# A change to a kernel

A Trainium2 kernel in raw Bass. Each change is traced through the code before it is run; then its result is given, and at the end why.

## The inputs

The reference program's inputs, by name, type and shape:

~~~text
x: float32 [1, 4096, 512]
ctx_1024: float32 [1, 3202, 512]
g_xattn: float32 [1]
g_ffn: float32 [1]
L0_xattn_w_sim: float32 [1536]
L0_xattn_b_sim: float32 [1]
L0_xattn_W_qv: float32 [2048, 512]
L0_xattn_b_qv: float32 [512]
L0_ffn_w_router: float32 [512, 8]
L0_ffn_b_router: float32 [8]
L0_ffn_w1: float32 [8, 512, 2048]
L0_ffn_b1: float32 [8, 2048]
L0_ffn_w2: float32 [8, 2048, 512]
L0_ffn_b2: float32 [8, 512]
~~~

## The kernel

This version passes the check below. Parts that the changes do not touch are left out, as marked.

~~~python
from contextlib import ExitStack
import concourse.bass as bass
from concourse import mybir
ALU = mybir.AluOpType
ACT = mybir.ActivationFunctionType
F32 = mybir.dt.float32
F16 = mybir.dt.float16
I32 = mybir.dt.int32
U32 = mybir.dt.uint32
AX = mybir.AxisListType
RMAX = bass.bass_isa.ReduceOp.max
P = 128
TOP = 14
EXPONENT = 0x7F800000
TINY = 2.0 ** -100
LN_SCALE = 2.0 ** 10
P_SCALE = 2.0 ** 15
LN_EPS = 1e-5
EARLY = 30000
SMALL = 51700
NEVER = -1e30
class Steps:
    def __init__(self, eng, sem, call, per, start=0):
        self.eng, self.sem, self.per, self.n = eng, sem, per, 0
        self.base = call * per + start
    def step(self, instruction):
        instruction.then_inc(self.sem, 1)
        self.n += 1
        assert self.n <= self.per
    def wait(self):
        self.eng.wait_ge(self.sem, self.base + self.n)
    def link(self, instruction):
        self.step(instruction)
        self.wait()
def apart(eng, passed):
    eng.sem_inc(passed, 1)
def bcast(ap, n):
    return ap[:, None, :].broadcast_to([ap.shape[0], n, ap.shape[1]])
def spread(ap, n):
    return ap[:, :, None].broadcast_to([ap.shape[0], ap.shape[1], n])
def cutter(arena):
    off = [0]
    def take(shape, dtype, at=None):
        n = 1
        for s in shape:
            n *= s
        words = n * (2 if dtype == F16 else 4) // 4
        a = off[0] if at is None else at
        if at is None:
            off[0] += words
        assert a + words <= arena.shape[1], (a + words, arena.shape)
        v = arena[:, a:a + words]
        if dtype != F32:
            v = v.bitcast(dtype)
        names = "abcdef"[:len(shape)]
        if len(shape) > 1:
            v = v.rearrange(f"p ({' '.join(names)}) -> p {' '.join(names)}",
                            **{names[i]: shape[i] for i in range(1, len(shape))})
        return v
    return take, off
class ExpertWeights:
    CH = 8
    SK = 6
    def __init__(self, nc, st, arena, at, w1, b1, w2):
        def sem(name):
            return st.enter_context(nc.semaphore(name))
# ... lines 67 to 69 left out
        take, _ = cutter(arena[:, at:])
# ... lines 71 to 75 left out
        self.wp2, self.s1, self.s2, self.inv1, self.inv2, self.hb, self.hp2, self.sh = (
            take([1], F32) for _ in range(8))
# ... lines 78 to 84 left out
    def load(self, sp, e, second):
        D, F, KF = self.D, self.F, self.KF
# ... lines 87 to 99 left out
    def max_part(self, dve, u, c):
        dve.wait_ge(self.raw_loaded[c], 16 * (u + 1))
        n = self.KD * self.F // 4
        s = Steps(dve, self.mx_step, u, 5)
        s.n = c
        s.step(dve.tensor_reduce(self.mw4[:, c:c + 1], self.raw[:, c * n:(c + 1) * n], AX.X, ALU.max,
                                 apply_absolute_value=True))
        if c == 3:
            s.wait()
            s.step(dve.tensor_reduce(self.mw, self.mw4, AX.X, ALU.max))
    def scales(self, dve, u, second):
        s = Steps(dve, self.s_step, u, self.SK)
# ... lines 112 to 114 left out
        s.link(dve.tensor_scalar(wp2.bitcast(I32), mw.bitcast(I32), EXPONENT, None, ALU.bitwise_and))
        if second:
            s.step(dve.tensor_scalar(self.s2.bitcast(I32), wp2.bitcast(I32), -1, float((254 + TOP) << 23),
                                     ALU.mult, ALU.add))
            s.link(dve.tensor_scalar(self.inv2, wp2, hp2[:, 0:1], 2.0 ** (-2 * TOP), ALU.mult, ALU.mult))
            s.n += 2
            dve.sem_inc(self.s_step, 2)
        else:
            s.step(dve.tensor_scalar(self.s1.bitcast(I32), wp2.bitcast(I32), -1, float((254 + TOP) << 23),
                                     ALU.mult, ALU.add))
            s.link(dve.scalar_tensor_tensor(out=hb, in0=mw, scalar=float(self.D), in1=self.mb, op0=ALU.mult,
                                            op1=ALU.add))
            s.link(dve.tensor_scalar(hp2.bitcast(I32), hb.bitcast(I32), EXPONENT, None, ALU.bitwise_and))
            dve.tensor_scalar(self.inv1, wp2, 2.0 ** -TOP / LN_SCALE, None, ALU.mult)
            s.link(dve.tensor_scalar(self.sh.bitcast(I32), hp2.bitcast(I32), -1, float((254 + TOP) << 23),
                                     ALU.mult, ALU.add))
# ... lines 131 to 145 left out
class MergeOperands:
    def __init__(self, nc, st, arena, at, NB, w_qv, b_qv, g_x, g_f, w_r, b_r, hc):
        def sem(name):
            return st.enter_context(nc.semaphore(name))
# ... lines 150 to 154 left out
        take, off = cutter(arena)
# ... lines 156 to 164 left out
        take, _ = cutter(arena[:, at:])
# ... lines 166 to 168 left out
        self.u, self.up2, self.sig, self.rp2, self.rsc = (take([1], F32) for _ in range(5))
        self.sc3 = take([3], F32)
        self.cY, self.cR, self.tx, self.tf, self.rw = (take([1], F32) for _ in range(5))
# ... lines 172 to 206 left out
    def max_router(self, dve):
        dve.wait_ge(self.p_loaded, 80)
        dve.tensor_reduce(self.mx[:, 4:5], self.wr.rearrange("p k e -> p (k e)"), AX.X, ALU.max,
# ... lines 210 to 214 left out
    def scales(self, dve):
# ... lines 216 to 219 left out
        s = Steps(dve, self.prep, 0, 40)
        s.link(dve.scalar_tensor_tensor(out=t1[:, 0:1], in0=mx[:, 3:4], scalar=32.0, in1=mx[:, 0:1],
                                        op0=ALU.mult, op1=ALU.add))
        s.link(dve.tensor_scalar(t1[:, 0:1], t1[:, 0:1], 1 / LN_SCALE, TINY, ALU.mult, ALU.max))
        s.link(dve.scalar_tensor_tensor(out=t1[:, 1:2], in0=mx[:, 2:3], scalar=32.0, in1=mx[:, 1:2],
                                        op0=ALU.mult, op1=ALU.max))
        s.link(dve.scalar_tensor_tensor(out=u, in0=t1[:, 1:2], scalar=cinv, in1=t1[:, 0:1],
                                        op0=ALU.mult, op1=ALU.max))
        s.link(dve.tensor_scalar(up2.bitcast(I32), u.bitcast(I32), EXPONENT, None, ALU.bitwise_and))
        s.link(dve.tensor_scalar(sig.bitcast(I32), up2.bitcast(I32), -1, float((254 + TOP) << 23),
                                 ALU.mult, ALU.add))
# ... lines 231 to 234 left out
        s.link(dve.tensor_scalar(rp2.bitcast(I32), t1[:, 0:1].bitcast(I32), EXPONENT, None, ALU.bitwise_and))
        s.step(dve.tensor_scalar(self.cR, rp2, 2.0 ** -TOP / LN_SCALE, None, ALU.mult))
        s.link(dve.tensor_scalar(rsc.bitcast(I32), rp2.bitcast(I32), -1, float((254 + TOP) << 23),
                                 ALU.mult, ALU.add))
        s.link(dve.tensor_scalar(wrs[:, :, 0, :], wr, rsc[:, 0:1], None, ALU.mult))
        s.step(dve.scalar_tensor_tensor(out=wrs[:, :, 1, :], in0=wr, scalar=rsc[:, 0:1], in1=wrs[:, :, 0, :],
                                        op0=ALU.mult, op1=ALU.subtract))
        self.steps = s.n
    def fold_hc(self, dve):
        s = Steps(dve, self.prep, 0, 40)
# ... lines 245 to 248 left out
    def fold_part(self, dve, k):
        s = Steps(dve, self.prep, 0, 40)
# ... lines 251 to 253 left out
        s.step(dve.scalar_tensor_tensor(out=self.W[:, k, :], in0=self.W[:, 3 * self.KD + k, :],
                                        scalar=self.hcn[:, k:k + 1], in1=self.W[:, k, :], op0=ALU.mult,
                                        op1=ALU.add))
        self.steps = s.n
    def factors(self, dve):
        s = Steps(dve, self.prep, 0, 40)
        s.n = self.steps
        dve.wait_ge(self.t_done, 2)
        s.step(dve.tensor_scalar(self.cY, self.up2, self.tx[:, 0:1], 2.0 ** -TOP, ALU.mult, ALU.mult))
# ... lines 263 to 273 left out
            pe.wait_ge(self.w_lo, k + 1)
            for s, r in ((0, 0), (0, 1), (1, 0)):
                mm = pe.matmul(out[:, q, :], self.ft[0][:, k // self.KD, s, k % self.KD, q * P:(q + 1) * P],
                               self.Wt[:, k, r, :], start=(k + s + r == 0), stop=(k == self.FT - 1 and s == 1))
        mm.then_inc(self.y_done, 1)
    def low(self, dve, k):
        dve.wait_ge(self.w_hi, k + 1)
        dve.scalar_tensor_tensor(out=self.Wt[:, k, 1, :], in0=self.W[:, k, :],
                                 scalar=self.sc3[:, k // self.KD:k // self.KD + 1],
                                 in1=self.Wt[:, k, 0, :], op0=ALU.mult, op1=ALU.subtract).then_inc(self.w_lo, 1)
def attention(nc, st, ps, arena, cst, x, ctx, w_sim, b_sim, feats, rows, hc_out, mg):
    D = x.shape[1]
    KD = D // P
    NI, J = x.shape[0], ctx.shape[0]
    IB = 256
    NB = NI // IB
    QT = IB // P
    U = NI // P
    JT = -(-J // P)
    FT = mg.FT
    JR = J - (JT - 1) * P
    TC = 4
    CW = TC * P
    NC = -(-J // CW)
    TILES = [(TC * c, min(TC * c + TC, JT)) for c in range(NC)]
    COLS = [(CW * c, min(CW * c + CW, J)) for c in range(NC)]
    NPAIR = JT // 2
    LAST = NC - 1
    LAG = 3
    XR = 4
    BLANKS = 3
    BY_PE = list(range(2 * TC)) + [TC * c + TC - 1 for c in range(2, LAST)]
    assert TILES[LAST][1] - TILES[LAST][0] == 2 and JT == 2 * NPAIR
    take, off = cutter(arena)
    ctxT = take([2 * KD, JT * P], F16)
    qT = take([QT, 2 * KD, P], F16)
    qh = take([QT, 2, D], F16)
    eh = take([QT, 2, D], F16)
    w23b = take([2, D], F32)
    w1b = take([D], F32)
    row0 = take([D], F32)
    assert off[0] == mg.scores
    S = take([2, J + -J % 4], F32)
    assert off[0] >= mg.end
    at = off[0]
    ctxN = take([JT, 2, D], F16)
    raw = take([JT, D], F32, at + 4 * D)
    at = off[0]
    PT = take([LAST, 2 * TC, P], F16)
    junk = take([CW * TC], F16, at + 4 * D)
    PTl = take([3, P], F16)
    stage = take([2, 2, CW], F16)
    stl = take([3, P], F16)
    xs = take([XR, QT, D], F32)
    feat = take([2, 2, 2, D], F16)
    hq, ehs, tmp, acc = (take([D], F32) for _ in range(4))
    blank = take([rows.shape[1]], F32)
    wmx = take([2], F32)
    bound, qp2, qscale, qrow = (take([1], F32) for _ in range(4))
# ... lines 333 to 338 stand in the diff
    zero, bs = take([1], F32), take([1], F32)
    stats, mv, sd, rs = take([QT, 6], F32), take([QT, 2], F32), take([QT], F32), take([QT], F32)
    gtop, ngt, f, fw = (take([1], F32) for _ in range(4))
    lneps, warm = take([1], F32), take([1], F32)
    ident, identf, onesf = cst["ident"], cst["identf"], cst["onesf"]
    hc, wtot, cinv_g = hc_out["hc"], hc_out["wtot"], hc_out["ctx_inv"]
    rowbuf = (row0, hq)
# ... lines 346 to 351 stand in the diff
    def sem(name):
        return st.enter_context(nc.semaphore(name))
    made, tail_zero, tail_loaded, setup, eye = (sem(s) for s in ("made", "tail_zero", "tail_loaded", "setup", "eye"))
# ... lines 355 to 360 stand in the diff
    x_loaded, ln_step, ln_sd, ln_hi, e_out = (sem(s) for s in ("x_loaded", "ln_step", "ln_sd", "ln_hi", "e_out"))
    ew_made = sem("ew_made")
    row_step, row_hi, q0_done, q0_ready = (sem(s) for s in ("row_step", "row_high", "q0_done", "q0_ready"))
    q_turned = [sem(f"q_turned_{q}") for q in range(QT)]
    qk_done, scores_ready, max_done, m_step, exp_done, hi_done, p_ready, l_step, av_done = (
        sem(s) for s in ("qk_done", "scores_ready", "max_done", "m_step", "exp_done", "hi_done", "p_ready",
                         "l_step", "av_done"))
    pt_turned = [sem(f"pt_turned_{c}") for c in range(NC)]
    acc_step, f_hi, f_lo = (sem(s) for s in ("acc_step", "f_hi", "f_lo"))
    f_out = [sem(f"f_out_{v}") for v in range(2)]
    hc_step, hc_w, top_done, hc_all, f_ready, hc_done = (sem(s) for s in (
        "hc_step", "hc_w", "top_done", "hc_all", "f_ready", "hc_done"))
    rows_blank = sem("rows_blank")
    sp_passed, dve_passed = sem("sp_passed"), sem("dve_passed")
    mg.f_lo, mg.f_all = f_lo, 2 * U
    LK = 5 * QT + 2
    RK, MK, GK, HK = 3, 2, 4, 7
    COPIES = (0, 32, 64)
    UNIT0 = LAG + 2 * (LAST - LAG) + 1
    def slot(par, c):
        return S[:, par, COLS[c][0]:COLS[c][1]]
    def xrow(b, q):
        return xs[:, bass.ds(b % XR, 1), q, :].rearrange("p o d -> p (o d)")
    def sync(sp):
        def load_x(b):
            if not isinstance(b, int) or b:
                sp.wait_ge(x_loaded, 16 * b)
                apart(sp, sp_passed)
            sp.dma_start(xs[:, bass.ds(b % XR, 1)].rearrange("p o q d -> p (o q) d"),
                         x[bass.ds(b * IB, IB), :].rearrange("(q p) d -> p q d", p=P)).then_inc(x_loaded, 16)
        def load_ctx(c):
            a, z = TILES[c]
            z = min(z, JT - 1)
            sp.dma_start(raw[:, a:z, :], ctx[a * P:z * P, :].rearrange("(j p) d -> p j d", p=P))\
                .then_inc(ctx_loaded[c], 16)
        def turn_ctx(j):
            sp.wait_ge(c_lo, j // 2 + 1)
            sp.dma_start_transpose(ctxT[:, :, j * P:(j + 1) * P], ctxN[:, j].rearrange("p s d -> p (s d)"))\
                .then_inc(ct_turned[j // TC], 16)
        def turn_q(u, q):
            sp.wait_ge(row_step, RK * (u + 1))
            apart(sp, sp_passed)
            sp.wait_ge(qk_done, UNIT0 if isinstance(u, int) and u == 2 else NC * (u - 1))
            apart(sp, sp_passed)
            sp.dma_start_transpose(qT[:, q], qh[:, q].rearrange("p s d -> p (s d)")).then_inc(q_turned[q], 16)
        def turn_p(u, c):
            sp.wait_ge(p_ready, NC * u + c + 1)
            apart(sp, sp_passed)
            if not isinstance(u, int) or u:
                sp.wait_ge(av_done, NC * (u - 1) + c + 1)
                apart(sp, sp_passed)
            if c < LAST:
                sp.dma_start_transpose(PT[:, c], stage[:, c % 2].rearrange("p s j -> p (s j)"))\
                    .then_inc(pt_turned[c], 16)
            else:
                sp.dma_start_transpose(PTl, stl.rearrange("p n j -> p (n j)")).then_inc(pt_turned[c], 16)
        def store_e(b):
            sp.wait_ge(ln_step, LK * b + 4 * QT + 1)
            apart(sp, sp_passed)
# ... lines 420 to 504 left out
    def gpsimd(pool):
# ... lines 506 to 509 left out
        pool.memset(identf, 0.0).then_inc(made, 1)
        pool.memset(raw[:, JT - 1, :], 0.0).then_inc(tail_zero, 1)
        pool.wait_ge(made, 5)
        pool.affine_select(out=identf, in_=identf, compare_op=ALU.not_equal, fill=1.0, base=0,
# ... lines 514 to 519 left out
    def vector(dve):
        def norm_stats(b):
            s = Steps(dve, ln_step, b, LK)
# ... lines 523 to 525 left out
            s.wait()
            apart(dve, dve_passed)
            for q in range(QT):
                s.step(dve.bn_aggr(mv[:, q, :], stats[:, q, :]))
        def norm(b):
            s = Steps(dve, ln_step, b, LK)
            s.n = 2 * QT
            dve.wait_ge(ln_sd, b + 1)
            s.link(dve.reciprocal(rs, sd))
            for q in range(QT):
                s.step(dve.tensor_scalar(xrow(b, q), xrow(b, q), mv[:, q, 0:1], rs[:, q:q + 1],
                                         ALU.subtract, ALU.mult))
        def norm_lo(b):
            s = Steps(dve, ln_step, b, LK)
            s.n = 3 * QT + 1
            for q in range(QT):
                dve.wait_ge(ln_hi, QT * b + q + 1)
                s.step(dve.tensor_tensor(eh[:, q, 1, :], xrow(b, q), eh[:, q, 0, :], ALU.subtract))
        def norm_weight(b):
            s = Steps(dve, ln_step, b, LK)
            s.n = 4 * QT + 1
            for q in range(QT):
                if q:
                    s.wait()
                if isinstance(b, int):
                    s.step(dve.tensor_tensor_reduce(out=tmp, in0=xrow(b, q), in1=w1b, scale=1.0, scalar=0.0,
                                                    op0=ALU.mult, op1=ALU.add, accum_out=ewt[:, q:q + 1]))
                else:
                    dve.tensor_tensor(tmp, xrow(b, q), w1b, ALU.mult).then_inc(ew_made, 1)
                    dve.wait_ge(ew_made, QT * (b - 3) + q + 1)
                    s.step(dve.tensor_reduce(ewt[:, q:q + 1], tmp, AX.X, ALU.add))
            s.wait()
            s.step(dve.tensor_scalar(ew[:, bass.ds(b * QT, QT)], ewt, 1 / LN_SCALE, bs[:, 0:1], ALU.mult, ALU.add))
        def query_rows(u, b, q, row, at):
            s = Steps(dve, row_step, u, RK, at)
            if not isinstance(u, int) or u:
                s.wait()
            dve.wait_ge(ln_step, LK * b + 3 * QT + 1)
            s.link(dve.scalar_tensor_tensor(out=row, in0=xrow(b, q), scalar=qrow[:, 0:1], in1=w23b[:, 1, :],
                                            op0=ALU.mult, op1=ALU.mult))
            s.step(dve.scalar_tensor_tensor(out=row, in0=w23b[:, 0, :], scalar=qscale[:, 0:1], in1=row,
                                            op0=ALU.mult, op1=ALU.add))
        def query_lo(u, q, row):
            dve.wait_ge(row_hi, u + 1)
            dve.tensor_tensor(qh[:, q, 1, :], row, qh[:, q, 0, :], ALU.subtract).then_inc(row_step, 1)
        def chunk_scale(c):
            s = Steps(dve, g_step, c, GK)
            p2 = gp2[:, c:c + 1]
            dve.wait_ge(n_done, c + 1)
            s.link(dve.tensor_scalar(p2.bitcast(I32), psN[c % 2][:, c:c + 1].bitcast(I32), 0.5, float(127 << 22),
                                     ALU.mult, ALU.add))
            s.link(dve.tensor_scalar(p2.bitcast(I32), p2.bitcast(I32), EXPONENT, None, ALU.bitwise_and))
            s.step(dve.tensor_scalar(gscale[:, c:c + 1].bitcast(I32), p2.bitcast(I32), -1, float((254 + TOP) << 23),
                                     ALU.mult, ALU.add))
            s.step(dve.tensor_scalar(sinv[:, c:c + 1], p2, qp2[:, 0:1], 2.0 ** (-2 * TOP), ALU.mult, ALU.mult))
        def common_scale():
            s = Steps(dve, common, 0, 4)
            dve.wait_ge(g_step, GK * NC)
            s.link(dve.tensor_reduce(gmax, gp2, AX.X, ALU.max))
# ... lines 585 to 591 stand in the diff
                                     scalar=gscale[:, 2 * p // TC:2 * p // TC + 1],
                                     in1=ctxN[:, 2 * p:2 * p + 2, 0, :], op0=ALU.mult, op1=ALU.subtract)\
               .then_inc(c_lo, 1)
        def turned(n):
            j = BY_PE[n]
            dve.wait_ge(ct_done, n + 1)
            dve.tensor_copy(ctxT[:, :, j * P:(j + 1) * P], psT[n % 2]).then_inc(ct_out[n % 2], 1)
        def tail_low():
            low = slice(COPIES[1], COPIES[1] + JR)
            dve.wait_ge(ct_turned[LAST], 32)
            dve.tensor_copy(ctxN[low, JT - 1, 0, :], ctxN[low, JT - 1, 1, :]).then_inc(c_tail, 1)
        def chunk_max(n, par, c):
            dve.wait_ge(scores_ready, n + 1)
            dve.tensor_reduce(mxc[:, par, c:c + 1], slot(par, c), AX.X, ALU.max).then_inc(max_done, 1)
        def row_max(u, par, count):
            s = Steps(dve, m_step, u, MK)
            dve.wait_ge(max_done, count)
            s.link(dve.tensor_reduce(m[:, par:par + 1], mxc[:, par, :], AX.X, ALU.max))
            s.step(dve.tensor_scalar(neg[:, par:par + 1], m[:, par:par + 1], -1.0, None, ALU.mult))
        def low(u, par, c):
            dve.wait_ge(hi_done, NC * u + c + 1)
            p = slot(par, c)
            if c < LAST:
                dve.scalar_tensor_tensor(out=stage[:, c % 2, 1, :], in0=p, scalar=pscale[:, c:c + 1],
                                         in1=stage[:, c % 2, 0, :], op0=ALU.mult, op1=ALU.subtract)\
                   .then_inc(p_ready, 1)
            else:
                dve.scalar_tensor_tensor(out=stl[:, 1, :], in0=p[:, 0:P], scalar=pscale[:, c:c + 1],
                                         in1=stl[:, 0, :], op0=ALU.mult, op1=ALU.subtract)
                dve.scalar_tensor_tensor(out=stl[:, 2, COPIES[2]:COPIES[2] + JR], in0=p[:, P:P + JR],
                                         scalar=pscale[:, c:c + 1], in1=stl[:, 2, 0:JR], op0=ALU.mult,
                                         op1=ALU.subtract).then_inc(p_ready, 1)
        def row_sum(u, par):
            s = Steps(dve, l_step, u, 2)
            dve.wait_ge(exp_done, NC * (u + 1))
            s.link(dve.tensor_reduce(lt, ls[:, par, :], AX.X, ALU.add))
            s.step(dve.reciprocal(R[:, par:par + 1], lt))
        def pool_top(u, b, par):
            s = Steps(dve, hc_step, u, HK)
            if not isinstance(u, int) or u:
                s.wait()
            dve.wait_ge(ln_step, LK * (b + 1))
            s.link(dve.tensor_tensor(tz[:, 1:2], m[:, par:par + 1], ew[:, bass.ds(u, 1)], ALU.add))
            s.link(dve.tensor_tensor(new, tz[:, 0:1], tz[:, 1:2], ALU.max))
            s.step(dve.tensor_scalar(npool, new, -1.0, None, ALU.mult))
        def pool_rows(u, b, q):
            s = Steps(dve, hc_step, u, HK)
            s.n = 3
            dve.wait_ge(hc_w, u + 1)
            s.link(dve.tensor_scalar(tmp, xrow(b, q), rw[:, 1:2], None, ALU.mult))
            s.step(dve.scalar_tensor_tensor(out=acc, in0=acc, scalar=rw[:, 0:1], in1=tmp, op0=ALU.mult, op1=ALU.add))
            s.step(dve.scalar_tensor_tensor(out=wt, in0=wt, scalar=rw[:, 0:1], in1=rw[:, 1:2], op0=ALU.mult,
                                            op1=ALU.add))
            s.step(dve.tensor_copy(tz[:, 0:1], new))
        def outputs(u, b, q):
# ... lines 647 to 653 stand in the diff
            for n, v in enumerate((hq, ehs)):
                dve.wait_ge(f_hi, 2 * u + n + 1)
                dve.tensor_tensor(feat[:, q, n, 1, :], v, feat[:, q, n, 0, :], ALU.subtract).then_inc(f_lo, 1)
        def half(b, i, first=False, last=False, norms=True):
            u = 2 * b + i
            par, old = i, 1 - i
            ob = b if i else b - 1
            for c in range(NC):
                if not last:
                    chunk_max(NC * u + c, par, c)
                if not (last and i):
                    low(u - 1, old, c)
                if c == 0 and not (last and i):
                    pool_top(u - 1, ob, old)
                if c == 1 and not (first and not i):
                    outputs(u - 3, b - 1 if i else b + XR - 2, old)
                if c == 2:
                    if not (first and not i):
                        output_lows(u - 3, old)
                    if not (last and i):
                        pool_rows(u - 1, ob, old)
                if norms and not i:
                    if c == 2:
                        norm_stats(b + 1)
                    if c == 3:
                        norm(b + 1)
                    if c == 4:
                        norm_lo(b + 1)
                    if c == 5:
                        norm_weight(b + 1)
                if norms and i:
                    if c in (2, 4):
                        q = c // 2 - 1
                        query_rows(2 * b + 2 + q, b + 1, q, row0, 0)
                    if c in (3, 5):
                        q = c // 2 - 1
                        query_lo(2 * b + 2 + q, q, row0)
                if last and not i:
                    if c == 4:
                        total_top()
                    if c == 5:
                        total_weight()
                    if c == 6:
                        mg.max_router(dve)
                if last and i:
                    if c == 2:
                        total_rows()
                    if c == 3:
                        mg.scales(dve)
                        mg.fold_hc(dve)
                        for k in range(KD):
                            mg.fold_part(dve, k)
            if not (last and i):
                row_sum(u - 1, old)
            if not last:
                row_max(u, par, NC * (u + 1))
        def total_top():
            s = Steps(dve, hc_all, 0, 4)
            dve.wait_ge(top_done, 1)
            s.link(dve.tensor_reduce(gtop, psX, AX.X, ALU.max))
# ... lines 714 to 727 left out
        s = Steps(dve, setup, 0, 10)
        s.n = 3
        dve.wait_ge(w23_loaded, 16)
        s.link(dve.tensor_reduce(wmx, w23b, AX.X, ALU.max, apply_absolute_value=True))
        s.link(dve.scalar_tensor_tensor(out=bound, in0=wmx[:, 1:2], scalar=32.0, in1=wmx[:, 0:1],
                                        op0=ALU.mult, op1=ALU.add))
        s.link(dve.tensor_scalar(bound, bound, TINY, None, ALU.max))
        s.link(dve.tensor_scalar(qp2.bitcast(I32), bound.bitcast(I32), EXPONENT, None, ALU.bitwise_and))
        s.link(dve.tensor_scalar(qscale.bitcast(I32), qp2.bitcast(I32), -1, float((254 + TOP) << 23),
                                 ALU.mult, ALU.add))
        s.link(dve.tensor_scalar(qrow, qscale, 1 / LN_SCALE, None, ALU.mult))
        query_rows(0, 0, 0, rowbuf[0], 0)
        chunk_scale(0)
        query_rows(0, 0, 1, rowbuf[1], 2)
        query_lo(0, 0, rowbuf[0])
        split_low(0)
        query_lo(1, 1, rowbuf[1])
        dve.wait_ge(made, 6)
        dve.tensor_copy(ident, identf).then_inc(eye, 1)
        split_low(1)
        chunk_scale(1)
        dve.wait_ge(q0_done, 2)
        dve.tensor_copy(qT[:, 1], psT[1]).then_inc(q0_ready, 1)
        turned(1)
        split_low(2)
        turned(3)
        split_low(3)
        norm_lo(0)
        for t in range(NC):
            if t + 2 < NC:
                chunk_scale(t + 2)
            if t == 1:
                dve.wait_ge(w1_loaded, 32)
                norm_weight(0)
            if t == 2:
                norm_stats(1)
            if t == 3:
                norm(1)
            if t == 4:
                norm_lo(1)
            if t == 5:
                norm_weight(1)
                common_scale()
            if t == 0:
                turned(5)
                turned(7)
            elif 2 <= t + 1 < LAST:
                turned(2 * TC + t - 1)
            if t == 5:
                query_rows(2, 1, 0, row0, 0)
            chunk_max(t if t <= LAG else LAG + 2 * (t - LAG), 0, t)
            if t == LAST:
                row_max(0, 0, UNIT0)
            if t >= LAG:
                chunk_max(LAG + 2 * (t - LAG) + 1, 1, t - LAG)
            if t == 5:
                query_lo(2, 0, row0)
            for p in range(2 * t + 4, min(2 * t + 6, NPAIR)):
                split_low(p)
        query_rows(3, 1, 1, row0, 0)
        for c in range(NC):
            low(0, 0, c)
            if c + LAST - LAG + 1 < NC:
                chunk_max(UNIT0 + 1 + c, 1, c + LAST - LAG + 1)
# ... lines 792 to 797 stand in the diff
                pool_rows(0, 0, 0)
        row_sum(0, 0)
        half(1, 0, first=True)
        half(1, 1, first=True)
        with dve.Fori(2, NB - 1) as b:
            half(b, 0)
            half(b, 1)
        for i in range(2):
            half(NB - 1, i, norms=False)
        for i in range(2):
            half(NB, i, last=True, norms=False)
        for k in range(FT):
            mg.low(dve, k)
        mg.factors(dve)
        outputs(U - 1, NB - 1, 1)
        output_lows(U - 1, 1)
    def scalar(act):
        def squares(c):
            a, z = TILES[c]
            act.wait_ge(ctx_loaded[c], 16)
            if c == LAST:
                act.wait_ge(tail_loaded, 16 * len(COPIES))
            if c:
                act.wait_ge(c_sum, c)
            act.activation(junk[:, 0:(z - a) * D], raw[:, a:z, :].rearrange("p j d -> p (j d)"), ACT.Square,
                           accum_out=csum[:, c:c + 1]).then_inc(c_sum, 1)
        def split_high(p):
            act.wait_ge(g_step, GK * (2 * p // TC) + 3)
            if p >= 2:
                act.wait_ge(c_lo, p - 1)
            act.activation(ctxN[:, 2 * p:2 * p + 2, 0, :], raw[:, 2 * p:2 * p + 2, :], ACT.Identity,
                           bias=zero[:, 0:1], scale=gscale[:, 2 * p // TC:2 * p // TC + 1]).then_inc(c_hi, 1)
        def turned(n):
            j = BY_PE[n]
            act.wait_ge(ct_done, n + 1)
            act.copy(ctxT[:, :, j * P:(j + 1) * P], psT[n % 2]).then_inc(ct_out[n % 2], 1)
        def query_high(u, q, row, ready):
            act.wait_ge(row_step, ready)
            if not isinstance(u, int) or u >= 4:
                act.wait_ge(q_turned[q], 8 * (u - q) - 16)
            act.copy(qh[:, q, 0, :], row).then_inc(row_hi, 1)
        def norm_sd(b):
            act.wait_ge(ln_step, LK * b + 2 * QT)
            act.activation(sd, mv[:, :, 1], ACT.Sqrt, bias=lneps[:, 0:1], scale=1 / LN_SCALE ** 2)\
               .then_inc(ln_sd, 1)
        def norm_hi(b):
            if not isinstance(b, int) or b:
                act.wait_ge(e_out, 16 * b)
            for q in range(QT):
                act.wait_ge(ln_step, LK * b + 2 * QT + 2 + q)
                act.copy(eh[:, q, 0, :], xrow(b, q)).then_inc(ln_hi, 1)
        def scores(n, bank, par, c, freed=None):
            act.wait_ge(qk_done, n + 1)
            if freed is not None:
                act.wait_ge(p_ready, freed)
            w = COLS[c][1] - COLS[c][0]
            act.activation(slot(par, c), psS[bank][:, 0:w], ACT.Identity, bias=zero[:, 0:1],
                           scale=sinv[:, c:c + 1]).then_inc(scores_ready, 1)
        def probabilities(u, par, c):
            p = slot(par, c)
# ... lines 858 to 874 left out
            else:
                act.activation(stl[:, 0, :], p[:, 0:P], ACT.Identity, bias=zero[:, 0:1], scale=pscale[:, c:c + 1])
                to = stl[:, 2, 0:2 * 32].rearrange("p (r c) -> p r c", c=32)[:, :, 0:JR]
                act.activation(to, p[:, None, P:P + JR].broadcast_to([P, 2, JR]), ACT.Identity, bias=zero[:, 0:1],
# ... lines 879 to 882 left out
        def output_highs(u, q):
            for n, v in enumerate((hq, ehs)):
# ... lines 885 to 950 left out
        act.wait_ge(common, 4)
# ... lines 952 to 974 left out
    def tensor(pe):
        def sums(c):
            pe.wait_ge(c_sum, c + 1)
            if c >= 2:
                pe.wait_ge(g_step, GK * (c - 2) + 1)
            pe.matmul(psN[c % 2][:, c:c + 1], onesf, csum[:, c:c + 1], start=True, stop=True).then_inc(n_done, 1)
# ... lines 981 to 997 left out
        def products(u, q, c, first=False):
# ... lines 999 to 1002 left out
            for j in range(a, z):
                if j == JT - 1:
                    mm = pe.matmul(psO[q], PTl[:, 2, :], ctxN[:, j, 0, :], start=False, stop=True)
                    continue
                for s, r in ((0, 0), (0, 1), (1, 0)):
                    turned = PT[:, c, s * TC + j - a, :] if c < LAST else PTl[:, s, :]
                    mm = pe.matmul(psO[q], turned, ctxN[:, j, r, :], start=(j + s + r == 0), stop=False)
            mm.then_inc(av_done, 1)
        def half(b, i, first=False, last=False):
            u = 2 * b + i
            for c in range(NC):
                if not last:
                    if c == 0:
                        pe.wait_ge(q_turned[i], 16 * b)
                    pe.wait_ge(scores_ready, NC * u + c - 1)
                    scores(c % 4, i, c)
                if first and not i and c == LAST:
                    pe.wait_ge(c_tail, 1)
                products(u - 2, i, c, first)
                if last and not i and c == 4:
                    pe.wait_ge(hc_step, HK * U)
                    pe.wait_ge(scores_ready, NC * U)
                    pe.matmul(psX, tz[:, 0:1].broadcast_to([P, P]), identf, start=True, stop=True).then_inc(top_done, 1)
                if last and i and c == 0:
                    pe.wait_ge(hc_all, 3)
                    for k in range(KD):
                        pe.matmul(psH[:, k:k + 1], acc[:, k * P:(k + 1) * P], f, start=True, stop=True)
                    pe.matmul(psH[:, KD:KD + 1], onesf, fw, start=True, stop=True).then_inc(hc_done, 1)
        pe.wait_ge(made, 3)
        sums(0)
        pe.wait_ge(eye, 1)
        for q in range(QT):
            pe.wait_ge(row_step, 2 * QT + q + 1)
            for s in range(2):
                for k in range(KD):
                    mm = pe.transpose(psT[q][:, s * KD + k, :], qh[:, q, s, k * P:(k + 1) * P], ident)
            mm.then_inc(q0_done, 1)
        sums(1)
        pe.wait_ge(q0_ready, QT)
        for n in range(TC):
            turn(n)
        for t in range(NC):
            if t + 2 < NC:
                sums(t + 2)
            if t < 2:
                for v in range(2):
                    pe.wait_ge(ct_out[v], 2 * t + 2)
            else:
                if t < LAST:
                    n = 2 * TC + t - 2
                    pe.wait_ge(ct_out[n % 2], n // 2 + 1)
                pe.wait_ge(ct_turned[t], 16 * (3 if t < LAST else 2))
            n = t if t <= LAG else LAG + 2 * (t - LAG)
            if n >= 4:
                pe.wait_ge(scores_ready, n - 3)
            scores(n % 4, 0, t)
            if t == 0:
                for n in range(TC, 2 * TC):
                    turn(n)
            elif t + 1 < LAST:
                turn(2 * TC + t - 1)
            if t >= LAG:
# ... lines 1065 to 1070 stand in the diff
            scores(n % 4, 1, c)
        half(1, 0, first=True)
        half(1, 1, first=True)
        with pe.Fori(2, NB) as b:
            half(b, 0)
            half(b, 1)
        for i in range(2):
            half(NB, i, last=True)
        pe.wait_ge(scores_ready, NC * U)
        for q in range(QT):
            mg.merge(pe, q, psY_first)
        pe.wait_ge(acc_step, 2 * U)
    return sync, gpsimd, vector, scalar, tensor
def merge_and_route(nc, st, ps, arena, cst, x, feats, rows, x1_out, mg, ew):
    D = x.shape[1]
    KD = D // P
    NI = x.shape[0]
    IB = 256
    NB, QT = NI // IB, IB // P
    E = ew.E
    CAP = rows.shape[0] // E
    NS = E * CAP
    FT = mg.FT
    ROW = rows.shape[1]
    LAST = 3
    SPLITS = {2: (0, 1, 2), 3: (3, 4, 5), 4: (6, 7)}
    assert ew.CH == 8 and LAST == 3
    FAR = 8192.0
    take, _ = cutter(arena[:, mg.end:EARLY])
    Wt = mg.Wt
    ft, x2 = mg.ft, mg.x2
    xn = take([QT, D], F32)
    row = [take([QT, ROW], F32) for _ in range(2)]
    halves = [r.bitcast(F16) for r in row]
    xT = take([QT, 2, KD, P], F16)
    stats, mv, sd, rs = take([QT, 6], F32), take([QT, 2], F32), take([QT], F32), take([QT], F32)
    lneps = take([1], F32)
    iota8, tok = take([E], F32), take([NI // P], U32)
    lg, ex, gt = take([QT, E], F32), take([QT, E], F32), take([QT, E], F32)
    lm, lsum, lr = take([QT], F32), take([QT], F32), take([QT], F32)
    m8, ix = take([QT, 8], F32), take([QT, 8], U32)
    ixf = take([2, QT], F32)
    oh = take([2, QT, E], F32)
    mask = take([QT, E], F16)
    count = take([E], F32)
    base, pos, ohp = take([QT, E], F32), take([QT, E], F32), take([2, QT, E], F32)
    pk, kp, dst, away = (take([2, QT], F32) for _ in range(4))
    dsti = [take([2, QT], U32) for _ in range(2)]
    wk, wsum, wi = take([2, QT], F32), take([QT], F32), take([QT], F32)
    tri, ones = take([P], F16), take([P], F16)
    trif = take([P], F32)
    ident = cst["ident"]
    bqb, brb, wrs, cY, cR, tf = mg.bqb, mg.brb, mg.wrs, mg.cY, mg.cR, mg.tf
    psY, psY_first = [ps[:, 0:2, :], ps[:, 6:8, :]], ps[:, 2:4, :]
    psR = [ps[:, n, :].bitcast(F16).rearrange("p (c i) -> p c i", i=P) for n in (2, 5)]
    psG = ps[:, 3, 0:QT * E].rearrange("p (i e) -> p i e", e=E)
    psK = ps[:, 4, 0:2 * QT * E].rearrange("p (n e) -> p n e", e=E)
    psB = ps[:, 4, 0:P]
    def sem(name):
        return st.enter_context(nc.semaphore(name))
# ... lines 1131 to 1137 left out
    sent, row_free = [[sem(f"{name}_{v}") for v in range(2)] for name in ("sent", "row_free")]
# ... lines 1139 to 1141 left out
    RK = R1 + 17 + QT
# ... lines 1143 to 1196 left out
    def vector(dve):
        def y_part(b, v, q, first=False):
            s = Steps(dve, y_step, b, YK)
            s.n = 2 * q
            s.link(dve.tensor_tensor(x2[v][:, q, :], x2[v][:, q, :], bqb, ALU.add))
            dve.wait_ge(y_done, QT * b + q + 1)
            s.step(dve.scalar_tensor_tensor(out=x2[v][:, q, :], in0=(psY_first if first else psY[v])[:, q, :], scalar=cY[:, 0:1],
                                            in1=x2[v][:, q, :], op0=ALU.mult, op1=ALU.add))
        def norm_part(b, v, n):
            s = Steps(dve, y_step, b, YK)
# ... lines 1207 to 1223 left out
        def route_1(c):
            s = Steps(dve, r_step, c, RK)
            dve.wait_ge(logits, c + 1)
            s.link(dve.scalar_tensor_tensor(out=lg, in0=psG, scalar=cR[:, 0:1], in1=bcast(brb, QT),
                                            op0=ALU.mult, op1=ALU.add))
            s.link(dve.tensor_reduce(lm, lg, AX.X, ALU.max))
            s.link(dve.tensor_tensor(lg, lg, spread(lm, E), ALU.subtract))
            dve.wait_ge(e_done, c + 1)
            s.link(dve.tensor_reduce(lsum, ex, AX.X, ALU.add))
# ... lines 1233 to 1245 left out
            s.step(dve.tensor_tensor(mask, oh[:, 0], oh[:, 1], ALU.add))
            assert s.n == R1
        def route_2(c, v, n):
            s = Steps(dve, r_step, c, RK)
# ... lines 1250 to 1252 left out
            for q in range(1, QT):
                s.link(dve.tensor_tensor(base[:, q, :], base[:, q - 1, :], psK[:, QT + q - 1, :], ALU.add))
            s.step(dve.tensor_tensor(count, base[:, QT - 1, :], psK[:, 2 * QT - 1, :], ALU.add))
            s.link(dve.tensor_tensor(pos, psK[:, 0:QT, :], base, ALU.add))
# ... lines 1257 to 1259 left out
            s.link(dve.tensor_reduce(pk, ohp, AX.X, ALU.add))
            s.step(dve.tensor_scalar(kp, pk, float(CAP), None, ALU.is_lt))
            s.link(dve.tensor_scalar(away, pk, float(CAP), FAR, ALU.is_ge, ALU.mult))
            s.link(dve.scalar_tensor_tensor(out=dst, in0=ixf, scalar=float(CAP), in1=pk,
                                            op0=ALU.mult, op1=ALU.add))
            dve.wait_ge(row_free[v], n + 1)
            s.step(dve.tensor_tensor(dsti[v], dst, away, ALU.add))
            s.link(dve.tensor_tensor(wk, kp, m8[:, :, 0:2].rearrange("p q k -> p k q"), ALU.mult))
            s.link(dve.tensor_tensor(wsum, wk[:, 0, :], wk[:, 1, :], ALU.add))
# ... lines 1269 to 1277 left out
        s = Steps(dve, start, 0, 5)
# ... lines 1279 to 1296 left out
        dve.tensor_reduce(ew.mb, ew.b1n, AX.X, ALU.max, apply_absolute_value=True).then_inc(ew.init, 1)
# ... lines 1298 to 1353 left out
    def tensor(pe):
# ... lines 1355 to 1383 left out
        def body(b, v, n, old=True):
# ... lines 1385 to 1389 left out
            if not old:
                pe.wait_ge(ew.b1_loaded, 16)
                pe.transpose(psB, ew.b1n, cst["identf"]).then_inc(ew.b1_turned, 1)
# ... lines 1393 to 1405 left out
def experts(nc, st, ps, arena, cst, ew, b2, rows, out, sent, rows_sent):
    E, D, F, KD, KF, CH, SK = ew.E, ew.D, ew.F, ew.KD, ew.KF, ew.CH, ew.SK
# ... lines 1408 to 1412 left out
    take, off = cutter(arena[:, :EARLY])
# ... lines 1414 to 1417 left out
    h32 = [take([CAP], F32) for _ in range(2)]
# ... lines 1419 to 1421 left out
    o32 = [take([D], F32) for _ in range(2)]
    oa = [take([D], F32) for _ in range(2)]
    eq, da = take([ST], F32), take([ST], F32)
    al, tk = [take([ST], F32) for _ in range(2)], [take([ST], U32) for _ in range(2)]
    b1T, en, inv1, inv2, sh, s_step, s_lo = ew.b1T, ew.en, ew.inv1, ew.inv2, ew.sh, ew.s_step, ew.s_lo
    psH = ps[:, 0:4, 0:HALF].rearrange("p (v h) i -> p v h i", h=2)
    psO = ps[:, 4:6, :]
    def sem(name):
        return st.enter_context(nc.semaphore(name))
# ... lines 1431 to 1465 left out
    def gpsimd(pool):
        def add_rows(e, more=True):
            for t in range(ST):
                pool.wait_ge(o_scaled, ST * e + t + 1)
                apart(pool, ew.pool_passed)
                pool.indirect_dma_start(
                    out=out, out_offset=bass.IndirectOffsetOnAxis(ap=tk[1][:, t:t + 1], axis=0),
                    in_=oa[t % 2], in_offset=None, bounds_check=NT - 1, oob_is_err=False,
                    compute_op=ALU.add).then_inc(added, 16)
# ... lines 1475 to 1482 left out
    def vector(dve):
        def weights_of(e):
            s = Steps(dve, a_step, e, AK)
# ... lines 1486 to 1490 left out
            s.link(dve.tensor_tensor(al[0], da, info[:, :, 2], ALU.add))
        def keep_weights(e):
            s = Steps(dve, a_step, e, AK)
# ... lines 1494 to 1511 left out
        def layer_2(e, more=True):
            for t in range(ST):
# ... lines 1514 to 1519 left out
                dve.scalar_tensor_tensor(out=o32[t % 2], in0=psO[:, t % 2, :], scalar=inv2[:, 0:1], in1=b2b,
                                         op0=ALU.mult, op1=ALU.add).then_inc(o_bias, 1)
# ... lines 1522 to 1568 left out
    def tensor(pe):
# ... lines 1570 to 1583 left out
        def layer_2(e):
            pe.wait_ge(s_lo, CH * (2 * e + 2))
            for t in range(ST):
# ... lines 1587 to 1589 left out
                for f in range(KF):
                    if t == 0:
                        pe.wait_ge(h_lo, e * KF + f + 1)
                    for s, r in ((0, 0), (0, 1), (1, 0)):
                        mm = pe.matmul(psO[:, t % 2, :], hT[:, f, s, t * P:(t + 1) * P],
# ... lines 1595 to 1601 left out
def gated_layer(nc, x, ctx, g_x, g_f, w_sim, b_sim, w_qv, b_qv, w_r, b_r, w1, b1, w2, b2, out):
    x, ctx, out = (a.rearrange("o n d -> (o n) d") for a in (x, ctx, out))
    NI, D = x.shape
# ... lines 1605 to 1607 left out
    with ExitStack() as st:
        def sbuf(name, shape, dtype):
            return st.enter_context(nc.sbuf_tensor(name, shape, dtype))[:]
        arena = sbuf("arena", [P, 52400], F32)
        cst = {"ident": sbuf("ident", [P, P], F16), "identf": sbuf("identf", [P, P], F32),
# ... lines 1613 to 1615 left out
        ps = st.enter_context(nc.psum_tensor("ps", [P, 8, 512], F32))
# ... lines 1617 to 1619 left out
        sp_1, pool_1, dve_1, act_1, pe_1 = attention(nc, st, ps, arena[:, :SMALL], cst, x, ctx, w_sim, b_sim, feats,
                                                    rows, hc, mg)
        ew = ExpertWeights(nc, st, arena, EARLY, w1, b1, w2)
        sp_2, pool_2, dve_2, act_2, pe_2, sent = merge_and_route(nc, st, ps, arena, cst, x, feats, rows, out, mg, ew)
        sp_3, pool_3, dve_3, act_3, pe_3 = experts(nc, st, ps, arena, cst, ew, b2, rows, out,
# ... lines 1625 to 1627 left out
        def _(sp):
# ... lines 1629 to 1632 left out
        def _(pool):
# ... lines 1634 to 1637 left out
        def _(dve):
# ... lines 1639 to 1642 left out
        def _(act):
# ... lines 1644 to 1647 left out
        def _(pe):
# ... lines 1649 to 1667 left out
~~~

## The check

Each version is built for the chip and then run in the instruction-level simulator with its race detector on. The run must end, and the outputs must be finite and agree with the reference within bounds. A version can fail by a data race, a semaphore race, a deadlock, NaN or inf, wrong values, a read of memory that it has not written, or a refusal by the build. The simulator fills memory that was never written with NaN and refuses most reads of bytes that still belong to an earlier tile.

## Change 1, to the kernel above

~~~diff
--- before.py
+++ after.py
@@ -333,6 +333,7 @@
     ew, ewt = take([U], F32), take([QT], F32)
     csum, gp2, gscale, sinv, pscale = (take([NC], F32) for _ in range(5))
     gmax, gms = take([1], F32), take([1], F32)
+    vmax, vp2, vinv, hqs = (take([1], F32) for _ in range(4))
     mxc, ls = take([2, NC], F32), take([2, NC], F32)
     m, neg, R = take([2], F32), take([2], F32), take([2], F32)
     lt, tz, rw, new, npool, wt = take([1], F32), take([2], F32), take([2], F32), take([1], F32), take([1], F32), take([1], F32)
@@ -346,6 +347,7 @@
     psS = [ps[:, n, :] for n in range(4)]
     psO = [ps[:, 4 + n, :] for n in range(2)]
     psN = [ps[:, 4 + n, 0:NC] for n in range(2)]
+    psV = ps[:, 7, 0:P]
     psT = [ps[:, 6 + n, :].bitcast(F16).rearrange("p (k i) -> p k i", i=P) for n in range(2)]
     psY_first = ps[:, 2:4, :]
     psX, psH = ps[:, 0, 0:P], ps[:, 1, 0:KD + 1]
@@ -355,6 +357,7 @@
     w23_loaded, w1_loaded = sem("w23_loaded"), sem("w1_loaded")
     ctx_loaded = [sem(f"ctx_loaded_{c}") for c in range(NC)]
     c_sum, n_done, g_step, common = (sem(s) for s in ("c_sum", "n_done", "g_step", "common"))
+    v_step, v_done = sem("v_step"), sem("v_done")
     c_hi, c_lo, c_tail, ct_done = (sem(s) for s in ("c_hi", "c_lo", "c_tail", "ct_done"))
     ct_out = [sem(f"ct_out_{v}") for v in range(2)]
     ct_turned = {c: sem(f"ct_turned_{c}") for c in range(2, NC)}
@@ -585,7 +588,17 @@
             s.link(dve.tensor_scalar(gms.bitcast(I32), gmax.bitcast(I32), -1, float((254 + TOP) << 23),
                                      ALU.mult, ALU.add))
             s.step(dve.tensor_scalar(pscale, gp2, gms[:, 0:1], P_SCALE * 2.0 ** -TOP, ALU.mult, ALU.mult))
-            s.step(dve.tensor_scalar(cinv_g, gmax, 2.0 ** -TOP, None, ALU.mult))
+            dve.wait_ge(c_sum, NC)
+            s.step(dve.tensor_reduce(vmax, csum, AX.X, ALU.max))
+        def value_scale():
+            s = Steps(dve, v_step, 0, 6)
+            dve.wait_ge(v_done, 1)
+            s.link(dve.tensor_reduce(vp2, psV, AX.X, ALU.max))
+            s.link(dve.tensor_scalar(vp2.bitcast(I32), vp2.bitcast(I32), 0.5, float(127 << 22), ALU.mult, ALU.add))
+            s.link(dve.tensor_scalar(vp2.bitcast(I32), vp2.bitcast(I32), EXPONENT, None, ALU.bitwise_and))
+            s.link(dve.tensor_scalar(vinv.bitcast(I32), vp2.bitcast(I32), -1, float(254 << 23), ALU.mult, ALU.add))
+            s.step(dve.tensor_scalar(hqs, vinv, gmax[:, 0:1], 1 / P_SCALE, ALU.mult, ALU.mult))
+            s.link(dve.tensor_scalar(cinv_g, vp2, 2.0 ** -TOP, None, ALU.mult))
         def split_low(p):
             dve.wait_ge(c_hi, p + 1)
             dve.scalar_tensor_tensor(out=ctxN[:, 2 * p:2 * p + 2, 1, :], in0=raw[:, 2 * p:2 * p + 2, :],
@@ -647,7 +660,7 @@
             s = Steps(dve, acc_step, u, 2)
             dve.wait_ge(av_done, NC * (u + 1))
             dve.wait_ge(l_step, 2 * u + 2)
-            s.link(dve.tensor_scalar(hq, psO[q], R[:, q:q + 1], 1 / P_SCALE, ALU.mult, ALU.mult))
+            s.link(dve.tensor_scalar(hq, psO[q], R[:, q:q + 1], hqs[:, 0:1], ALU.mult, ALU.mult))
             s.step(dve.scalar_tensor_tensor(out=ehs, in0=hq, scalar=1 / LN_SCALE / 32, in1=xrow(b, q),
                                             op0=ALU.mult, op1=ALU.mult))
         def output_lows(u, q):
@@ -792,6 +805,7 @@
             if c == 0:
                 query_lo(3, 1, row0)
                 tail_low()
+                value_scale()
                 pool_top(0, 0, 0)
             if c == 2:
                 row_max(1, 1, 2 * NC)
@@ -1065,6 +1079,9 @@
                 n = LAG + 2 * (t - LAG) + 1
                 pe.wait_ge(scores_ready, n - 3)
                 scores(n % 4, 1, t - LAG)
+        pe.wait_ge(common, 4)
+        pe.wait_ge(g_step, GK * NC)
+        pe.matmul(psV, vmax.broadcast_to([P, P]), identf, start=True, stop=True).then_inc(v_done, 1)
         for c in range(LAST - LAG + 1, NC):
             n = UNIT0 + c - LAG
             pe.wait_ge(scores_ready, n - 3)
~~~

### Trace

1. The diff in order.
 - Four one-word F32 tiles `vmax, vp2, vinv, hqs` are added after `gmax, gms`.
 - `psV = ps[:, 7, 0:P]` names PSUM bank 7, which is also `psT[1]`.
 - Semaphores `v_step` and `v_done` are added.
 - `common_scale` loses the write of `cinv_g`. It gains a wait on `c_sum` and a max of `csum` into `vmax`.
 - `value_scale` is new. It reads `psV` and writes `vp2`, `vinv`, `hqs`, `cinv_g`.
 - `outputs` scales `hq` by `hqs[:, 0:1]` instead of `1 / P_SCALE`.
 - DVE calls `value_scale()` at `c == 0`, after `tail_low()`.
 - PE gains two waits and a matmul into `psV` after its `t` loop.

2. Sizes. `psT` views one bank as `2*KD` blocks of 128 F16, so KD = 4 and D = 512. `mg.max_router` at `c == 6` needs NC >= 7. DVE waits on `GK * NC` at t = 5, where `chunk_scale` has reached at most 7, so NC <= 8. With NC = 8, JT = 30 and the large tiles alone exceed 51700 words. So NC = 7, LAST = 6, JT = 26.

3. Space. The large tiles for JT = 26 are 13312 + 3*1024 + 1024 + 512 + 512 = 18432, then `S` about 6400 to 6464, `ctxN` 13312, then 3072 + 192 + 1024 + 192 + 4096 + 2048 = 10624, and 2048 for four rows. That gives about 50850 words. The width of `blank` is in lines left out, so the exact total cannot be formed. A row a little over D brings the sum to about 51550 of 51700. Growth is 4 words (16 bytes). The `cutter` assert stays unproven, though nothing printed points to it. The semaphore total is likewise not countable here, and growth is two.

4. Could the `psV` matmul overwrite a transpose in bank 7 that is still being read? `BY_PE` holds 8 + 4 = 12 entries, n = 0..11. PE turns the last one, n = 11 (bank 7), at t = 4. DVE reads it with `turned(2 * TC + t - 1)` = `turned(11)` and increments `ct_out[1]`. At t = 5, PE takes n = 2*TC + 3 = 11 and runs `pe.wait_ge(ct_out[n % 2], n // 2 + 1)`, a wait for 6. The odd n are 1, 3, 5, 7, 9, 11, exactly six increments, so every bank 7 read has completed before the new matmul. Even n sit in bank 6. `psN` and `psO` use banks 4 and 5, and the score banks are 0 to 3. `start=True` clears the written bits of bank 7, as the Trainium skill states in "PSUM — Partial Sum Buffer", but no accumulation group is open there.

5. After the matmul, who touches bank 7? DVE reads it behind `dve.wait_ge(v_done, 1)`, and the increment is attached to the matmul. The next printed user is `psY[1]`, banks 6 and 7, in the merge phase. DVE finished the read hundreds of instructions earlier, and the merge depends on DVE results such as `w_lo`. No collision is found.

6. Is the matmul's input ready? `csum` columns are written by ACT with `c_sum` + 1 each, 7 in all, and DVE waits for 7. `common` now counts `gmax` 1, `gms` 2, `pscale` 3, `vmax` 4, so the total is unchanged. `pe.wait_ge(common, 4)` therefore covers `vmax`, and `act.wait_ge(common, 4)` still covers `pscale`. `identf` is finished at `made` 6, DVE then increments `eye`, and PE waited on `eye` early. `vmax.broadcast_to([P, P])` as the stationary operand is a step-0 F32 read along the free dimension, partitions 0 to 127. The output, 128 columns by 128 partitions, fits one bank.

7. What does the matmul compute? `out[i, j] = sum_k vmax[k] * ident[k, j] = vmax[j]`, so each partition holds all 128 values and the reduce over X gives the global maximum. The operand order is right.

8. Can the new waits deadlock? PE reaches them after issuing all scores of t = 6. `common_scale` at DVE t = 5 needs `g_step` 28. DVE issued `chunk_scale(6)` at t = 4, fed by PE `sums(6)` at t = 4. So `common` reaches 4 without anything PE does after its loop. On the other side, DVE finished its loop only after `chunk_max(10, 1, 3)`, that is `scores_ready` 11, and by then PE has issued all of the loop's scores. PE then lacks only `common` and `g_step`, already satisfied. `low(0, 0, 0)` precedes `value_scale` and needs `hi_done` from ACT, which rests on `row_max(0, 0, UNIT0)`, done earlier on DVE. The printed lines show no cycle.

9. `value_scale` counts: reduce 1, sqrt estimate 2, mask 3, `vinv` 4, `hqs` 5, `cinv_g` 6, with `per` = 6. The first four are linked, so each dependent read waits. The Trainium skill warns in "VectorE: DVE Perf Modes" that the DRAIN does not protect a same-engine read-after-write. `hqs` is only stepped, but `cinv_g` does not read it, and the final link waits for 6, so both have landed. `gmax` was linked in `common_scale`.

10. Does `hqs` exist before use? The first `outputs` call is in `half(1, 1, first=True)` at c == 1 (u - 3 = 0), after the `low` loop. The two pointer scalars `R[:, q:q + 1]` and `hqs[:, 0:1]` are both F32, and one PSUM tensor input is allowed.

11. Does moving `cinv_g` strand a reader? The printed reader is `mg.scales`, on DVE at `last and i`, c == 3, far behind the v_step wait. No printed reader sits between the old and new places. Some uses may be in lines left out.

12. Arithmetic. `psO` = h * L * 2^29 / gmax, because `pscale` = gp2 * 2^15 / gmax and `gscale` = 2^14 / gp2. `vinv` has bits (254<<23) - bits(vp2), so it is 1/vp2. `hqs` = gmax / (vp2 * 2^15), so `hq` = h * 2^14 / vp2. `cinv_g` = vp2 * 2^-14 is its exact inverse. `ehs` follows `hq`, so one factor serves both.

13. Can `hq` overflow F16 now that the bound is tighter? |h| is at most max|ctx|, at most sqrt(max csum). The estimate 0.5*bits + (127<<22), masked, gives the floor power of two, so the ratio is below 2 and `hq` is below 2^15, under 65504. For `ehs`, a normalised row is at most sqrt(512), about 22.6, and the division by 32 keeps it under `hq`'s bound. The taken maximum is over all chunks and partitions, so no row escapes it. `u` in `mg.scales` takes a max with the other term, so a smaller `cinv` is absorbed.

14. Weighing. No fault was followed to failure. The riskiest new access is PE's write of bank 7 through `psV`, closed by `pe.wait_ge(ct_out[n % 2], n // 2 + 1)` at t = 5. What remains open is the space total, the semaphore total and unseen users of `cinv_g`. The forecast is that the version will pass.

Verdict before the run: it passes the check (chance of passing: 88 in 100).

### Result

The version passed the check. It also gave the right result on a Trainium2 chip.

## Why change 1 passed

A near version failed with a data race:

~~~text
PsumBankConflict: PSUM bank conflict (core 0): PE WRITE(ps) and the earlier DVE READ(ps) both use PSUM bank 4, partitions 0-31, and nothing orders them: the earlier instruction is DVE instruction #121 and engine PE is only synchronized with DVE instructions through #117.
Prior Instruction I-1354 : DVE TensorReduce wait:S[v_done]>=1 out=[dt.float32@arena_set+51418:[[52400, 128], [1, 1]]] in=[dt.float32@ps_set+2048:[[4096, 128], [1, 128]]] op=AluOpType.max axis=AxisListType.X  update:S[v_step]++1
[cut]
~~~

From that version to this one:

~~~diff
--- before.py
+++ after.py
@@ -348,5 +348,5 @@
     psO = [ps[:, 4 + n, :] for n in range(2)]
     psN = [ps[:, 4 + n, 0:NC] for n in range(2)]
-    psV = ps[:, 4, 0:P]
+    psV = ps[:, 7, 0:P]
     psT = [ps[:, 6 + n, :].bitcast(F16).rearrange("p (k i) -> p k i", i=P) for n in range(2)]
     psY_first = ps[:, 2:4, :]
~~~

The weak place is the PSUM bank lent to `psV`. `value_scale` reads it on DVE after `tail_low()`, while PE has gone on, with no wait on `v_step` in the printed lines.

With `ps[:, 4, 0:P]` the bank is that of `psO[0]`. The message's input `ps_set+2048` is 4 * 512, the start of bank 4, and its wait is `v_done`, so instruction #121 is the first reduce of `value_scale`. Counting back through `tail_low`, `query_lo` and `chunk_max` makes #117 likely `low(0, 0, 0)`. Its `p_ready` lets `turn_p` run and, likely through `pt_turned`, PE's first `products` into `psO[0]`. That chain stops four instructions before the read, so the write is unordered. The message does not name the PE instruction.

Bank 7 has no such writer nearby. Earlier reads of `psT[1]` end before `pe.wait_ge(ct_out[n % 2], n // 2 + 1)` passes at t = 5 (n = 11, value 6). The next printed writer is the merge's `psY[1]`, behind `w_lo`, whose DVE increments come after `value_scale`.

The rule comes from the message and the Trainium skill ("PSUM — Partial Sum Buffer"): a TensorE write and a VectorE read of one bank and quadrant must be ordered, whatever the address. The simulator and chip passes are both reported; the near version on a chip is not run.

The trace in hindsight. Steps 4 and 5 together decide it: step 4 orders old bank 7 reads before the new write, and step 5 finds no later writer until the merge. Step 5 covers the direction in which the near version broke, although step 14 names only the other.

Recounted: 12 `BY_PE` entries, six odd turns, 7 chunks, `common` 4, `v_step` 6, and the scale 2^29 / gmax.

The result settles the open space, semaphore and `cinv_g` doubts. The message also puts `vp2` at word 51418; the printed tiles after it then end at 51491, under 51700. Steps 3, 8 and 11 rested partly on left-out lines (the width of `blank`, ACT's path to `hi_done`, unseen readers).

To carry over. When a one-off matmul borrows a PSUM bank, check both sides: that the bank's old readers finish before the write, and that the bank's next writer is ordered after the new read, not merely after an earlier instruction of the reading engine.
